# Tanh recurrence with a residual, then a gated residual scaling

A Trainium2 kernel in Tile, and a series of changes to it. Each change is traced through the code, then its result is given.

The kernel runs 256 steps of a tanh recurrence, adds each hidden state to its input, and multiplies by `factor`, which is two plus a sigmoid gate because the gated Haar transform scales every coefficient alike. For each pair of steps after the first an `XWork` forms the input product on the tensor engine from three `F32R` splits, sums it in `mixed` and `main`, stores it to DRAM and reloads it as `xw` tiles. From step 1 on the hidden-state product uses seven half-size products; the kernel's sums stand in eight PSUM banks named by tag. From step 12 on, `beside_x` runs between groups of steps: it reloads the coming sums, multiplies the next pair, scales finished steps on GpSimd and stores them. `manual_schedule` keeps the named engines in code order, while generated semaphores and the slots of each tag order the rest.

## The reference

~~~python
import numpy as np
import jax
import jax.numpy as jnp
def _softmax(x, axis=-1):
    return jax.nn.softmax(x, axis=axis)
def _gelu(x):
    return jax.nn.gelu(x, approximate=True)
def _silu(x):
    return jax.nn.silu(x)
def _sigmoid(x):
    return jax.nn.sigmoid(x)
def _layernorm(x, axis=-1, eps=1e-5):
    m = jnp.mean(x, axis=axis, keepdims=True)
    v = jnp.var(x, axis=axis, keepdims=True)
    return (x - m) / jnp.sqrt(v + eps)
def _scatter_add(tgt, idx, src, axis=0):
    return tgt.at[idx].add(src)
def _segment_sum(src, seg, n):
    return jax.ops.segment_sum(src, seg, n)
kernel_name = 'mk_cond_resid_d2_seqx_1024_8a9c8b'
def setup_inputs(seed: int = 0):
    np.random.seed(seed)
    _w = jnp.asarray
    def _rec_inputs():
        import jax
        import jax.numpy as jnp
        _rk = jax.random.key(seed)
        x = -0.000125 + 0.9999 * jax.random.normal(jax.random.fold_in(_rk, 1), (64, 256, 1024), jnp.float32)
        _lenS = 256 - jax.random.randint(jax.random.fold_in(_rk, 7), (64,), 0, max(1, 256 // 4) + 1, jnp.int32)
        _lenS2 = 256 - jax.random.randint(jax.random.fold_in(_rk, 8), (64,), 0, max(1, 256 // 4) + 1, jnp.int32)
        cond_1024 = (-0.00493535 + 1.00056 * jax.random.normal(jax.random.fold_in(_rk, 11), (64, 1024), jnp.float32))
        return x, cond_1024
    x, cond_1024 = _rec_inputs()
    def _L0_cond_setup():
        import jax, jax.numpy as jnp
        import numpy as np
        N, T, D, H = (64, 512, 1024, 1024)
        key = jax.random.key(seed)
        k1, k2, k3, k4 = jax.random.split(key, 4)
        x = jax.random.normal(k1, (N, T, D), dtype=jnp.float32)
        h0 = jax.random.normal(k2, (N, H), dtype=jnp.float32)
        Wx = jax.random.normal(k3, (D, H), dtype=jnp.float32) / np.sqrt(D)
        Wh = jax.random.normal(k4, (H, H), dtype=jnp.float32) / np.sqrt(H)
        b = jnp.zeros((H,), dtype=jnp.float32)
        return {'x': x, 'h0': h0, 'Wx': Wx, 'Wh': Wh, 'b': b}
    _L0_cond_all = _L0_cond_setup()
    _L0_cond_in = {k: v for k, v in _L0_cond_all.items() if k in ('Wx', 'Wh', 'b', )}
    del _L0_cond_all
    def _L1_cond_setup():
        import jax, jax.numpy as jnp
        import numpy as np
        INV_SQRT2 = 0.7071067811865476
        key = jax.random.key(seed)
        k1, k2, k3, k4 = jax.random.split(key, 4)
        B, N, d = (8, 4096, 1024)
        scale = 1.0 / np.sqrt(d)
        return {'v': jax.random.normal(k1, (B, N, d), dtype=jnp.float32), 'q_pool': jax.random.normal(k2, (B, d), dtype=jnp.float32), 'W1': jax.random.normal(k3, (d, d), dtype=jnp.float32) * scale, 'b1': jnp.zeros((d,), dtype=jnp.float32), 'W2': jax.random.normal(k4, (d, d), dtype=jnp.float32) * scale, 'b2': jnp.zeros((d,), dtype=jnp.float32)}
    _L1_cond_all = _L1_cond_setup()
    _L1_cond_in = {k: v for k, v in _L1_cond_all.items() if k in ('W1', 'b1', 'W2', 'b2', )}
    del _L1_cond_all
    return {
        "x": x,
        "cond_1024": cond_1024,
        "L0_cond_Wx": _L0_cond_in["Wx"],
        "L0_cond_Wh": _L0_cond_in["Wh"],
        "L0_cond_b": _L0_cond_in["b"],
        "L1_cond_W1": _L1_cond_in["W1"],
        "L1_cond_b1": _L1_cond_in["b1"],
        "L1_cond_W2": _L1_cond_in["W2"],
        "L1_cond_b2": _L1_cond_in["b2"],
    }
def reference(x, cond_1024, L0_cond_Wx, L0_cond_Wh, L0_cond_b, L1_cond_W1, L1_cond_b1, L1_cond_W2, L1_cond_b2):
    import jax
    import jax.numpy as jnp
    def _L0_cond_ref(x, h0, Wx, Wh, b):
        import jax, jax.numpy as jnp
        import numpy as np
        N, T, D, H = (64, 512, 1024, 1024)
        xW = jnp.einsum('ntd,dh->nth', x, Wx) + b
        xW_t = jnp.swapaxes(xW, 0, 1)
        def step(prev_h, xw):
            next_h = jnp.tanh(prev_h @ Wh + xw)
            return (next_h, next_h)
        _, h_t = jax.lax.scan(step, h0, xW_t)
        return jnp.swapaxes(h_t, 0, 1)
    def _L1_cond_ref(v, q_pool, W1, b1, W2, b2):
        import jax, jax.numpy as jnp
        import numpy as np
        INV_SQRT2 = 0.7071067811865476
        B, N, d = v.shape
        h = jax.nn.silu(q_pool @ W1.T + b1)
        gate = jax.nn.sigmoid(h @ W2.T + b2)[:, None, :]
        levels = int(np.log2(N))
        a = v
        details = []
        for _ in range(levels):
            e, o = (a[:, 0::2], a[:, 1::2])
            details.append((e - o) * INV_SQRT2)
            a = (e + o) * INV_SQRT2
        a = a * gate
        for dc in reversed(details):
            dc = dc * gate
            e = (a + dc) * INV_SQRT2
            o = (a - dc) * INV_SQRT2
            n = e.shape[1]
            a = jnp.stack([e, o], axis=2).reshape(B, 2 * n, d)
        return v + a
    x = x + _L0_cond_ref(x, cond_1024, L0_cond_Wx, L0_cond_Wh, L0_cond_b)
    x = x + _L1_cond_ref(x, cond_1024, L1_cond_W1, L1_cond_b1, L1_cond_W2, L1_cond_b2)
    return x
~~~

## The kernel

This version passes the check below.

~~~python
from contextlib import ExitStack
import numpy as np
import concourse.bacc as bacc
import concourse.bass as bass
import concourse.tile as tile
from concourse import mybir
from concourse._compat import with_exitstack
from concourse.bass_utils import run_bass_kernel_spmd
F32 = mybir.dt.float32
F32R = mybir.dt.float32r
I32 = mybir.dt.int32
BF16 = mybir.dt.bfloat16
AF = mybir.ActivationFunctionType
ALU = mybir.AluOpType
N, T, D = 64, 256, 1024
P = 128
R = 32
Q = P // R
B = D // P
G = N // R
F = D // Q
W = G * F
E = F // 2
KB = B // 2
S = 2
M = 3
NP = T // S
HALF = 512
HIGH = -(1 << 12)
UP = float(1 << 12)
DOWN = 1.0 / UP
WARM = 6
LATE = 3
AHEAD = 2
ALONE = LATE + B + 1
RINGS = 1024
@with_exitstack
def tile_cond_resid(
    ctx: ExitStack,
    tc: tile.TileContext,
    xT: bass.AP,
    xN: bass.AP,
    condT: bass.AP,
    wx: bass.AP,
    wh: bass.AP,
    w1T: bass.AP,
    w2T: bass.AP,
    b: bass.AP,
    b1: bass.AP,
    b2: bass.AP,
    yT: bass.AP,
):
    nc = tc.nc
    const = ctx.enter_context(tc.tile_pool(name="const", bufs=1))
    wpool = ctx.enter_context(tc.tile_pool(name="weights", bufs=B))
    slabs = ctx.enter_context(tc.tile_pool(name="slabs", bufs=AHEAD + 4))
    split = ctx.enter_context(tc.tile_pool(name="split", bufs=1))
    xwpool = ctx.enter_context(tc.tile_pool(name="xw", bufs=3))
    work = ctx.enter_context(tc.tile_pool(name="work", bufs=2))
    sums = ctx.enter_context(tc.tile_pool(name="sums", bufs=1))
    dram = ctx.enter_context(tc.tile_pool(name="dram", bufs=2, space=bass.MemoryType.DRAM))
    one_pool = ctx.enter_context(tc.tile_pool(name="acc1", bufs=1, space=bass.MemoryType.PSUM))
    pairs = {}
    def slab(name: str):
        return slabs.tile([P, D], F32, tag="slab", name=name)
    def load_x(i: int):
        pairs[i] = slab(f"x{i}")
        return nc.sync.dma_start(out=pairs[i], in_=xT[i])
    def high_bits(v, name: str):
        t = split.tile([P, D], I32, tag="high", name=name)
        nc.vector.tensor_scalar(out=t, in0=v.bitcast(I32), scalar1=HIGH, scalar2=None, op0=ALU.bitwise_and)
        return t[:].bitcast(F32)
    def sums_tile(name: str):
        return wpool.tile([P, D], F32, tag="t", bufs=3 * KB // 2, name=name)
    def load_weight(k: int):
        raw = sums_tile(f"wx{k}") if k < 3 * KB // 2 else slab(f"wx{k}")
        (nc.sync if k else nc.scalar).dma_start(out=raw, in_=wx[k])
        return raw
    def split_weight(raw, k: int) -> list:
        w0 = high_bits(raw[:], f"wx_high{k}")
        three = [wpool.tile([P, D], F32R, tag=f"wx{i}", name=f"wx{i}_{k}") for i in range(3)]
        nc.scalar.copy(three[0], w0)
        nc.vector.tensor_sub(three[1], raw, w0)
        w1 = three[1][:].bitcast(F32)
        nc.vector.scalar_tensor_tensor(out=three[2], in0=w1, scalar=-UP, in1=w0, op0=ALU.mult, op1=ALU.add)
        nc.scalar.activation(three[1], w1, AF.Copy, scale=UP)
        return three
    def load_bias(v: bass.AP, pool, tag: str, name: str):
        t = pool.tile([P, G, F], F32, tag=tag, name=name)
        for q in range(Q):
            for g in range(G):
                nc.sync.dma_start(out=t[q * R : (q + 1) * R, g, :], in_=v[q : q + 1, :].broadcast_to((R, F)))
        return t[:].rearrange("p g f -> p (g f)")
    def halves(w):
        v = w[:].rearrange("p (q c e) -> p c q e", q=Q, c=2)
        return v[:, 0], v[:, 1]
    class StrassenWeight:
        def __init__(self, raw: list):
            b11, b12, b21, b22 = ([halves(v)[c] for v in raw[r * KB : (r + 1) * KB]] for r in range(2) for c in range(2))
            self.b12 = b12
            self.sides = {1: b11, 2: b21, 3: b22, 7: b12}
        def new(self, i: int, a: list, b: list) -> None:
            out = self.sides[i] = []
            for k in range(KB):
                if k % 2 == 0:
                    two = sums_tile(f"t{i}_{k}")[:].rearrange("p (k q e) -> p k q e", k=2, q=Q)
                out.append(two[:, k % 2])
                nc.vector.tensor_sub(out[k], a[k], b[k])
        def first(self) -> None:
            self.new(5, self.b12, self.sides[1])
        def second(self) -> None:
            self.new(6, self.sides[3], self.sides[5])
        def third(self) -> None:
            b = self.sides
            for k in range(KB):
                nc.vector.tensor_sub(self.b12[k], b[3][k], self.b12[k])
        def fourth(self) -> None:
            self.new(4, self.sides[2], self.sides[6])
    def strassen_product(out, a, i: int, first: bool = False) -> None:
        for k in range(KB):
            for q in range(Q):
                nc.tensor.matmul(
                    out=out[q * R : (q + 1) * R],
                    lhsT=a[:, k * R : (k + 1) * R],
                    rhs=wh_s.sides[i][k][:, q],
                    start=first and k == 0,
                    stop=k == KB - 1,
                    skip_group_check=True,
                    tile_position=(0, q * R),
                )
    def plain_product(ps, vT, w, k: int, of=None, start: bool = True, stop: bool = True) -> None:
        for g in range(G):
            col = of(g) if of else (g * B + k) * R
            for q in range(Q):
                nc.tensor.matmul(
                    out=ps[q * R : (q + 1) * R, g * F : (g + 1) * F],
                    lhsT=vT[:, col : col + R],
                    rhs=w[:, q * F : (q + 1) * F],
                    start=start and k == 0 and g == 0,
                    stop=stop and k == B - 1,
                    skip_group_check=True,
                    tile_position=(0, q * R),
                )
    def strassen_sides(hT, t: int):
        a11, a12, a21, a22 = (hT[:, i * E : (i + 1) * E] for i in range(4))
        s = sums.tile([P, 4, E], F32, tag="s", name=f"s{t}")
        nc.vector.tensor_add(s[:, 0], a21, a22)
        nc.vector.tensor_sub(s[:, 2], a11, a21)
        nc.vector.tensor_sub(s[:, 1], s[:, 0], a11)
        nc.vector.tensor_sub(s[:, 3], a12, s[:, 1])
        return {1: a11, 2: a12, 3: s[:, 3], 4: a22, 5: s[:, 0], 6: s[:, 1], 7: s[:, 2]}
    def flat(v):
        return v[:].rearrange("p i e -> p (i e)")
    def put(xw, t: int):
        acc = bank("acc", f"acc{t}")
        nc.scalar.copy(acc, flat(xw))
        return acc
    def h_product(acc, a: dict, t: int):
        m16, m57 = (bank(f"m{i}", f"m{i}_{t}") for i in (16, 57))
        m16, m5, m7 = m16[:, :E], m57[:, :E], m57[:, E : 2 * E]
        part = [acc[:, i * E : (i + 1) * E] for i in range(3)]
        y = sums.tile([P, 4, E], F32, tag="y", name=f"y{t}")
        u = sums.tile([P, E], F32, tag="u", name=f"u{t}")
        strassen_product(m16, a[1], 1, True)
        nc.scalar.copy(y[:, 0], m16)
        strassen_product(part[0], a[2], 2) if t != S else None
        strassen_product(m5, a[5], 5, True)
        strassen_product(m16, a[6], 6)
        nc.scalar.copy(u, m16)
        strassen_product(m7, a[7], 7)
        strassen_product(part[0], a[2], 2) if t == S else None
        if t == 1:
            for k in range(B - 2, B):
                gate_block(k)
        nc.vector.tensor_add(
            y[:, 1:3], m57[:, : 2 * E].rearrange("p (i e) -> p i e", i=2), u[:].unsqueeze(1).broadcast_to((P, 2, E))
        )
        nc.vector.tensor_add(y[:, 3], m7, y[:, 1])
        strassen_product(part[2], a[4], 4)
        strassen_product(part[1], a[3], 3)
        h = work.tile([P, W], F32, tag="h", bufs=1, name=f"h{t}")
        nc.vector.tensor_add(h, acc, flat(y))
        return h
    def bank(tag: str, name: str):
        return one_pool.tile([P, HALF], F32, tag=tag, name=name)
    def x_matmul(acc, v, which: int, h: int, k: int, start=False, stop=False) -> None:
        nc.tensor.matmul(
            out=acc[h],
            lhsT=v[:, k * P : (k + 1) * P],
            rhs=wx_s[k][which][:, h * HALF : (h + 1) * HALF],
            start=start and k == 0,
            stop=stop and k == B - 1,
        )
    class XWork:
        def __init__(self, i: int):
            self.i, x = i, pairs[i]
            self.high = high_bits(x[:], f"x_high{i}")
        def split(self) -> None:
            self.low()
            self.difference()
        def low(self) -> None:
            i, x = self.i, pairs[self.i]
            self.x1 = split.tile([P, D], F32R, tag="x1", name=f"x1_{i}")
            nc.vector.tensor_sub(self.x1, x, self.high)
        def difference(self) -> None:
            i = self.i
            self.x2 = split.tile([P, D], F32R, tag="x2", name=f"x2_{i}")
            nc.vector.scalar_tensor_tensor(
                out=self.x2, in0=self.high, scalar=1.0 + DOWN, in1=pairs[i], op0=ALU.mult, op1=ALU.subtract
            )
        def cast(self) -> None:
            self.x0 = split.tile([P, D], F32R, tag="x0", name=f"x0_{self.i}")
            nc.scalar.copy(self.x0, self.high)
        def begin(self) -> None:
            self.mixed = [bank(f"mixed{h}", f"mixed{h}_{self.i}") for h in range(2)]
            self.main = [bank(f"main{h}", f"main{h}_{self.i}") for h in range(2)]
        def take_mixed(self) -> None:
            self.sum = split.tile([P, D], F32, tag="sum", name=f"sum_{self.i}")
            for h in range(2):
                s = self.sum[:, h * HALF : (h + 1) * HALF]
                nc.scalar.activation(s, self.mixed[h], AF.Copy, scale=-1.0)
                nc.gpsimd.tensor_add(s, s, b_row[:, h * HALF : (h + 1) * HALF])
        def block(self, k: int) -> None:
            for h in range(2):
                x_matmul(self.main, self.x0, 0, h, k, start=True)
            for h in range(2):
                x_matmul(self.mixed, self.x2, 2, h, k, True, True)
            for h in range(2):
                x_matmul(self.main, self.x1, 1, h, k, stop=True)
        def whole(self) -> None:
            self.begin()
            for h in range(2):
                for k in range(B):
                    x_matmul(self.mixed, self.x2, 2, h, k, True, True)
            for h in range(2):
                for k in range(B):
                    x_matmul(self.main, self.x1, 1, h, k, start=True)
            for h in range(2):
                for k in range(B):
                    x_matmul(self.main, self.x0, 0, h, k, stop=True)
        def first(self) -> None:
            self.cast()
            self.begin()
            def low() -> None:
                for k in range(B):
                    x_matmul(self.main, self.x1, 1, 0, k, start=True)
            low() if self.i == 2 else None
            for h in range(2):
                for k in range(B):
                    x_matmul(self.mixed, self.x2, 2, h, k, True, True)
            self.take_mixed()
            low() if self.i > 2 else None
        def second(self) -> None:
            for k in range(B):
                x_matmul(self.main, self.x1, 1, 1, k, start=True)
            for h in range(2):
                for k in range(B):
                    x_matmul(self.main, self.x0, 0, h, k, stop=True)
        def finish(self) -> list:
            for h in range(2):
                self.finish_half(h)
            return self.relay()
        def finish_half(self, h: int) -> None:
            v = self.sum[:, h * HALF : (h + 1) * HALF]
            nc.vector.scalar_tensor_tensor(
                out=v, in0=self.main[h], scalar=1.0 + DOWN, in1=v, op0=ALU.mult, op1=ALU.add
            )
        def relay(self) -> list:
            return self.reload(self.store()[0])
        def store(self):
            d = dram.tile([P, D], F32, tag="sum_d", name=f"sum_d{self.i}")
            return d, nc.sync.dma_start(out=d, in_=self.sum)
        def reload(self, d, late: bool = False) -> list:
            d = d[:].rearrange("(s g m) (q f) -> s q m g f", s=S, g=G, q=Q)
            xw = []
            for s in range(S):
                name = f"xw{self.i * S + s}"
                if late and (self.i * S + s) % 4 == 3:
                    t = const.tile([P, 4, E], F32, tag="h0T", name=name)
                else:
                    t = xwpool.tile([P, 4, E], F32, tag="xw", name=name)
                for q in range(Q):
                    nc.sync.dma_start(
                        out=t[q * R : (q + 1) * R].rearrange("m (g c) e -> m g (c e)", g=G), in_=d[s, q]
                    )
                xw.append(t)
            return xw
    h0T = const.tile([P, W], F32, tag="h0T", name="h0T")
    b_row = const.tile([P, D], F32, tag="b_row", name="b_row")
    wx_raw = [load_weight(0)]
    pairs[0] = slab("x0")
    for part in (slice(0, 2 * P), slice(2 * P, D)):
        nc.sync.dma_start(out=pairs[0][:, part], in_=xT[0][:, part])
        if part.start == 0:
            wx_raw.append(load_weight(1))
    load_x(1)
    wx_raw += [load_weight(k) for k in range(2, B)]
    nc.sync.dma_start(out=h0T, in_=condT)
    wx_s, wh_raw = [], []
    for k in range(B):
        wh_raw.append(wpool.tile([P, D], F32, tag="wh", name=f"wh_{k}"))
        nc.sync.dma_start(out=wh_raw[k], in_=wh[k])
    b_n = load_bias(b.rearrange("o (q f) -> (o q) f", q=Q), xwpool, "xw", "b_n")
    nc.sync.dma_start(out=b_row, in_=b.broadcast_to((P, D)))
    load_x(2)
    ctx.enter_context(tc.manual_schedule(engines={mybir.EngineType.PE}))
    in_order = ExitStack()
    in_order.enter_context(tc.manual_schedule(engines={mybir.EngineType.DVE, mybir.EngineType.Activation}))
    idle = const.tile([P, W], BF16, tag="spare", name="idle")
    nc.vector.memset(idle, 0.0)
    for _ in range(WARM):
        nc.tensor.matmul(out=bank("m16", "unused"), lhsT=idle[:, :P], rhs=idle, start=True, stop=True)
    acc, acc1, gate_ps = bank("acc", "acc0"), bank("m57", "acc1_raw"), bank("gate", "gate_ps1")
    def x_block(k: int) -> None:
        for s, ps in enumerate((acc, acc1)):
            plain_product(ps, pairs[0], wx_raw[k], k, lambda g: (k * S + s) * N + g * R, stop=s == 1)
    def h_block(k: int) -> None:
        plain_product(acc, h0T, wh_raw[k], k, start=False)
    w1 = []
    def load_w1(k: int) -> None:
        w1.append(sums_tile(f"w1_{k}") if k < 3 * KB // 2 else slab(f"w1_{k}"))
        nc.sync.dma_start(out=w1[k], in_=w1T[k])
    def split_block(k: int) -> None:
        wx_s.append(split_weight(wx_raw[k], k))
    def gate_block(k: int) -> None:
        plain_product(gate_ps, h0T, w1[k], k)
    for k in range(B):
        x_block(k)
        split_block(k)
        if k == 0:
            now = XWork(1)
            now.split()
            now.cast()
            now.begin()
        if k in (3, 5):
            now.block(k // 4)
    for k in range(B):
        load_w1(k)
    for k in range(B):
        h_block(k)
    b1_n = load_bias(b1, const, "spare", "b1_n")
    def gate_hidden(z):
        tc.keep_in_program_order(nc.vector.tensor_add(z, gate_ps, z))
        s = work.tile([P, W], F32, tag="h", bufs=1, name="s1")
        nc.scalar.activation(s, z, AF.Sigmoid)
        nc.vector.tensor_mul(s, s, z)
        g1T = const.tile([P, W], F32, tag="factor", name="g1T")
        nc.vector.transpose(g1T, s)
        return g1T
    def gate_factor(z):
        nc.vector.tensor_add(z, gate_ps, z)
        nc.scalar.activation(z, z, AF.Sigmoid)
        factor = const.tile([P, W], F32, tag="factor", name="factor")
        nc.vector.transpose(factor, z)
        nc.vector.tensor_scalar_add(factor, factor, 2.0)
        return factor
    def blocks(v):
        return v[:].rearrange("p (g b m) -> p g b m", g=G, b=B)
    def x_step(t: int):
        x = pairs[t // S][:].rearrange("p (b s g m) -> p s g b m", b=B, s=S, g=G)
        return x[:, t % S]
    def of_step(x, s: int):
        return x[:].rearrange("p (b s g m) -> p s g b m", b=B, s=S, g=G)[:, s]
    def scale(x, s: int) -> None:
        nc.gpsimd.tensor_mul(of_step(x, s), of_step(x, s), blocks(factor))
    h = work.tile([P, W], F32, tag="h", bufs=1, name="h0")
    nc.vector.tensor_add(h, acc, b_n)
    kept, again, factor = [], [], None
    for t in range(ALONE):
        i, s = divmod(t, S)
        if s == 0 and t:
            xw = xw_next
        if t:
            h = h_product(acc, sides, t)
        hT = work.tile([P, W], F32, tag="hT", name=f"hT{t}")
        nc.scalar.activation(h, h, AF.Tanh)
        nc.vector.transpose(hT, h)
        sides = strassen_sides(hT, t)
        if t == 0:
            acc = bank("acc", "acc1")
            nc.vector.tensor_add(acc, acc1, b_n)
            for k in range(2, B):
                if k == B - 1:
                    for j in range(4):
                        gate_block(j)
                now.block(k)
            now.take_mixed()
            for k in range(4, B - 2):
                gate_block(k)
            later = XWork(2)
            wh_s = StrassenWeight(wh_raw)
            wh_s.first()
            wh_s.second()
            wh_s.third()
            wh_s.fourth()
            xw_next = now.finish()
            later.split()
        elif s == 0:
            acc = put(xw[1], t + 1)
            now.second()
            later = XWork(i + 2)
            later.split()
            xw_next = now.finish()
        if s == 1 and t + 1 < ALONE:
            now = later
            now.first()
            acc = put(xw_next[0], t + 1)
        if t == 1:
            in_order.close()
        if t == 2:
            g1T = gate_hidden(b1_n)
            b2_n = load_bias(b2, const, "h0T", "b2_n")
        x = pairs[i]
        if t == 0:
            hT0 = hT
        elif t == 1:
            for r, v in enumerate((hT0, hT)):
                tc.keep_in_program_order(nc.gpsimd.tensor_add(of_step(x, r), of_step(x, r), blocks(v)))
        elif t + 1 < ALONE:
            nc.gpsimd.tensor_add(of_step(x, s), of_step(x, s), blocks(hT))
        if LATE <= t < LATE + B:
            k = t - LATE
            if k == 0:
                gate_ps = bank("gate", "gate_ps2")
            w2 = slab(f"w2_{k}")
            nc.sync.dma_start(out=w2, in_=w2T[k])
            plain_product(gate_ps, g1T, w2, k)
            if k == B - 1:
                factor = gate_factor(b2_n)
        if t + 1 == ALONE:
            break
        if factor is not None:
            scale(x, s)
        elif s == S - 1:
            kept.append(dram.tile([P, D], F32, tag="kept", bufs=(LATE + B) // S, name=f"kept{i}"))
            nc.sync.dma_start(out=kept[i], in_=x)
        if s == S - 1:
            del pairs[i]
        if s == S - 1 or t + 2 == ALONE:
            load_x(i + 3)
    ctx.enter_context(
        tc.manual_schedule(
            engines={
                mybir.EngineType.DVE,
                mybir.EngineType.Activation,
                mybir.EngineType.Pool,
                mybir.EngineType.SP,
            }
        )
    )
    xws = {ALONE // S: xw_next}
    def quad(v, j: int):
        return v[:, j * E : (j + 1) * E]
    def put_part(t: int, j: int):
        part = bank(("acc", "m57", "gate")[j], f"acc{t}_{j}")[:, :E]
        nc.scalar.copy(part, xws[t // S][t % S][:, j])
        return part
    def residual(t: int, hT) -> None:
        v = x_step(t)
        nc.vector.tensor_add(v, v, blocks(hT))
    def not_ahead_of(dma, ins) -> None:
        tc.add_manual_dep(
            dma.ins,
            ins.ins.name,
            mybir.DependencyInfo(mybir.DependencyClass.Sync, mybir.DependencyReason.DATA),
            reason="transfers stay out of the products of h",
        )
    def store_y(i: int) -> None:
        nc.sync.dma_start(out=yT[i], in_=pairs.pop(i))
    groups = [M] * ((T - ALONE) // M - 1) + [(T - ALONE) % M + M]
    done = [ALONE // S - 1]
    loaded = [i + 3]
    def load_next() -> None:
        k = loaded[0] + 1
        if k > done[0] + 5:
            return
        if k < NP:
            load_x(k)
        elif k == NP:
            ends.append(slab("ends"))
            nc.sync.dma_start(out=ends[0][:, :W], in_=xN)
        loaded[0] = k
    def store_done(t: int) -> None:
        while (done[0] + 1) * S <= t + 1:
            store_y(done[0])
            done[0] += 1
    def beside_x(t: int, later, coming, scaled: list, end: int, mark):
        if later:
            d, dma = later.store()
            not_ahead_of(dma, mark)
        fresh = loaded[0] < NP
        load_next()
        if later:
            xws[later.i] = later.reload(d, True)
        now, half = coming, len(scaled) // 2
        many = now.i + 1 < NP and now.i <= end // S
        now.whole()
        residual(t, hT)
        for r in scaled[: half + 1]:
            scale(pairs[r // S], r % S)
        if many:
            store_done(scaled[half])
            load_next()
        now.take_mixed()
        if mark:
            accs[:] = [put_part(t + 1, j) for j in range(3)]
        def prepare():
            if now.i + 1 == NP:
                return None
            nxt = XWork(now.i + 1)
            nxt.difference()
            nxt.low()
            return nxt
        nxt = prepare()
        if not fresh and not factors:
            x_n, factor_n = ends[0][:, :W], ends[0][:, W:]
            nc.vector.transpose(factor_n, factor)
            nc.vector.tensor_mul(x_n, x_n, factor_n)
            factors.append(factor_n)
        now.finish_half(0)
        now.finish_half(1)
        for r in scaled[half + 1 :]:
            scale(pairs[r // S], r % S)
        kept_step()
        if now.i <= end // S:
            d, _ = now.store()
            store_done(t)
            xws[now.i] = now.reload(d, True)
            if many:
                now = nxt
                now.cast()
                now.whole()
                now.take_mixed()
                nxt = prepare()
                now.finish_half(0)
                now.finish_half(1)
                return now, nxt
            return None, nxt
        store_done(t)
        return now, nxt
    again = []
    def kept_step() -> None:
        n, odd = divmod(gaps[0], 2)
        gaps[0] += 1
        def at(v, n: int):
            return v[n // S].rearrange("p (b s n) -> p s b n", b=B, s=S)[:, n % S]
        if n > S * len(kept):
            return
        if odd and again:
            v = again[0][:].rearrange("p (b g m) -> p g b m", b=B, g=G)
            nc.gpsimd.tensor_mul(v, v, blocks(factor))
        if not odd:
            if again:
                v = again.pop()[:].rearrange("p (b n) -> p b n", b=B)
                nc.sync.dma_start(out=at(yT, n - 1), in_=v)
            if n < S * len(kept):
                again.append(const.tile([P, W], F32, tag="spare", name=f"again{n}"))
                v = again[0][:].rearrange("p (b n) -> p b n", b=B)
                nc.sync.dma_start(out=v, in_=at(kept, n))
    accs = [put_part(ALONE, j) for j in range(3)]
    ends, factors, gaps = [], [], [0]
    later.cast()
    later, coming = beside_x(t, None, later, [t], t + groups[0], None)
    first = ALONE
    for t in range(ALONE, T):
        i, s = divmod(t, S)
        final = t == T - 1
        last_of_group = t == first + groups[0] - 1
        xw = xws[i][s]
        m16, m5, m7 = (bank(tag, f"{tag}_h{t}")[:, :E] for tag in ("m16", "main0", "main1"))
        y = sums.tile([P, 4, E], F32, tag="y", name=f"y{t}")
        u = sums.tile([P, E], F32, tag="u", name=f"u{t}")
        h = work.tile([P, W], F32, tag="h", bufs=1, name=f"h{t}")
        hT = None if final else work.tile([P, W], F32, tag="hT", name=f"hT{t}")
        nxt = [None] * 3
        def tanh(j: int) -> None:
            nc.scalar.activation(quad(h, j), quad(h, j), AF.Tanh)
        def transpose(j: int) -> None:
            if not final:
                nc.vector.transpose(quad(hT, j), quad(h, j))
        def put_next(j: int) -> None:
            if not last_of_group:
                nxt[j] = put_part(t + 1, j)
        def times_factor(v: slice) -> None:
            nc.vector.tensor_mul(h[:, v], h[:, v], ends[0][:, W + v.start : W + v.stop])
        def plus_x(v: slice) -> None:
            nc.vector.tensor_add(h[:, v], h[:, v], ends[0][:, v])
            nc.sync.dma_start(out=yT[i][:, W + v.start : W + v.stop], in_=h[:, v])
        strassen_product(m16, sides[1], 1, True)
        nc.scalar.copy(y[:, 0], m16)
        if t == first and coming is not None:
            coming.cast()
        strassen_product(accs[2], sides[4], 4)
        strassen_product(accs[0], sides[2], 2)
        strassen_product(m5, sides[5], 5, True)
        nc.vector.tensor_add(quad(h, 0), accs[0], y[:, 0])
        tanh(0)
        nc.vector.tensor_add(y[:, 3], m5, xw[:, 3])
        transpose(0)
        if final:
            times_factor(slice(0, E))
            plus_x(slice(0, E))
        elif t > T - 4:
            v = x_step(t - 1)
            nc.vector.tensor_mul(v, v, blocks(factor))
            store_y(i - 1) if t == T - S else None
        put_next(0)
        strassen_product(m16, sides[6], 6)
        mark = nc.scalar.copy(u, m16)
        nc.vector.tensor_add(y[:, 3], y[:, 3], u)
        nc.vector.tensor_add(y[:, 2], accs[2], u)
        put_next(2)
        strassen_product(m7, sides[7], 7, True)
        for o in (3, 2):
            nc.vector.tensor_add(quad(h, o), m7, y[:, o])
        tanh(3)
        tanh(2)
        nc.vector.tensor_add(y[:, 1], m5, u)
        transpose(3)
        strassen_product(accs[1], sides[3], 3)
        nc.vector.tensor_add(quad(h, 1), accs[1], y[:, 1])
        tanh(1)
        if final:
            times_factor(slice(F, W))
            times_factor(slice(E, F))
            plus_x(slice(E, F))
            plus_x(slice(F, W))
            break
        transpose(2)
        put_next(1)
        transpose(1)
        sides = strassen_sides(hT, t)
        accs = nxt
        if t == T - 2:
            last = slab("last")
            residual(t, hT)
            nc.vector.tensor_mul(blocks(last[:, :W]), x_step(t), blocks(factor))
            nc.sync.dma_start(out=yT[i][:, :W], in_=last[:, :W])
        elif last_of_group:
            group = range(first, t + 1)
            first = t + 1
            del groups[0]
            later, coming = beside_x(t, later, coming, list(group), t + groups[0], mark)
        else:
            residual(t, hT)
def kernel(x, cond_1024, L0_cond_Wx, L0_cond_Wh, L0_cond_b, L1_cond_W1, L1_cond_b1, L1_cond_W2, L1_cond_b2):
    def laid(a):
        return np.ascontiguousarray(np.asarray(a))
    def rows(w):
        return laid(np.asarray(w).reshape(Q, B, R, D).transpose(1, 0, 2, 3)).reshape(B, P, D)
    ins = {
        "xT": laid(np.asarray(x).reshape(N, NP, S, Q, B, R).transpose(1, 3, 5, 4, 2, 0)).reshape(NP, P, B * S * N),
        "xN": laid(np.asarray(x)[:, -1].reshape(G, R, Q, F).transpose(2, 1, 0, 3)).reshape(P, W),
        "condT": laid(np.asarray(cond_1024).reshape(G, R, Q, B, R).transpose(2, 4, 0, 3, 1)).reshape(P, W),
        "wx": rows(L0_cond_Wx),
        "wh": rows(L0_cond_Wh),
        "w1T": rows(np.asarray(L1_cond_W1).T),
        "w2T": rows(np.asarray(L1_cond_W2).T),
        "b": laid(L0_cond_b).reshape(1, D),
        "b1": laid(L1_cond_b1).reshape(Q, F),
        "b2": laid(L1_cond_b2).reshape(Q, F),
    }
    nc = bacc.Bacc("TRN2", target_bir_lowering=False, num_devices=1, dynamic_dma_scratch_size=RINGS)
    args = [nc.dram_tensor(name, a.shape, F32, kind="ExternalInput").ap() for name, a in ins.items()]
    args.append(nc.dram_tensor("yT", (NP, P, B * S * N), F32, kind="ExternalOutput").ap())
    with tile.TileContext(nc) as tc:
        tile_cond_resid(tc, *args)
    r = run_bass_kernel_spmd(nc, [ins], core_ids=[0])
    yT = r.results[0]["yT"]
    y = np.empty((G, R, NP, S, Q, B, R), np.float32)
    y[:, :, :-1] = yT[:-1].reshape(NP - 1, Q, R, B, S, G, R).transpose(5, 6, 0, 4, 1, 3, 2)
    y[:, :, -1] = yT[-1].reshape(Q, R, S, G, B, R).transpose(3, 5, 2, 0, 4, 1)
    y = y.reshape(N, T, D)
    y[:, -1] = yT[-1].reshape(Q, R, S, G, F)[:, :, 1].transpose(2, 1, 0, 3).reshape(N, D)
    return y
~~~

## The check

Each version is built for the chip and then run in the instruction-level simulator with its race detector on. The run must end, and the outputs must be finite and agree with the reference within bounds. A version can fail by a data race (a PSUM bank conflict among them), a semaphore race, a deadlock, NaN or inf, wrong values, a read of memory that it has not written, or a refusal by the build. The simulator fills memory that was never written with NaN and refuses most reads of bytes that still belong to an earlier tile. Tile gives a tile its slot at its first write; tiles of one tag take their slots in the order in which the code first writes them, while other ready work may be reordered; a deadlock over slots is found when the kernel is built.

## Change 1, to the kernel above

~~~diff
--- before.py
+++ after.py
@@ -23,7 +23,7 @@
 E = F // 2
 KB = B // 2
 S = 2
-M = 3
+M = 2
 NP = T // S
 HALF = 512
 HIGH = -(1 << 12)
@@ -34,6 +34,8 @@
 AHEAD = 2
 ALONE = LATE + B + 1
 RINGS = 1024
+BLOCK = 256
+PLACE = 60
 @with_exitstack
 def tile_cond_resid(
     ctx: ExitStack,
@@ -227,7 +229,7 @@
                 x_matmul(self.mixed, self.x2, 2, h, k, True, True)
             for h in range(2):
                 x_matmul(self.main, self.x1, 1, h, k, stop=True)
-        def whole(self) -> None:
+        def whole(self, aligned: bool = False) -> None:
             self.begin()
             for h in range(2):
                 for k in range(B):
@@ -237,6 +239,8 @@
                     x_matmul(self.main, self.x1, 1, h, k, start=True)
             for h in range(2):
                 for k in range(B):
+                    if aligned and h == 1 and k == B - 2:
+                        nc.tensor.addr_align(BLOCK, PLACE)
                     x_matmul(self.main, self.x0, 0, h, k, stop=True)
         def first(self) -> None:
             self.cast()
@@ -467,7 +471,7 @@
         )
     def store_y(i: int) -> None:
         nc.sync.dma_start(out=yT[i], in_=pairs.pop(i))
-    groups = [M] * ((T - ALONE) // M - 1) + [(T - ALONE) % M + M]
+    groups = [M] * ((T - ALONE) // M - 2) + [(T - ALONE) % M + 2 * M]
     done = [ALONE // S - 1]
     loaded = [i + 3]
     def load_next() -> None:
@@ -494,7 +498,7 @@
             xws[later.i] = later.reload(d, True)
         now, half = coming, len(scaled) // 2
         many = now.i + 1 < NP and now.i <= end // S
-        now.whole()
+        now.whole(not many)
         residual(t, hT)
         for r in scaled[: half + 1]:
             scale(pairs[r // S], r % S)
~~~

The change sets `M` to 2, recomputes `groups` so that the last one is longer, and places an `addr_align` among the last `x0` matmuls of `whole` when `many` is false. Two things are to be checked: whether every step from `ALONE` to `T` finds its `xws` tile reloaded before `put_part` reads it, and whether `addr_align` leaves the accumulation into `main` and the order on the tensor engine intact.

`groups` becomes 120 twos and one four, 244 steps from t = 12. At the start `xws` holds pair 6, for steps 12 and 13. The call at t = 11 multiplies `XWork(7)`; 7 <= 13 // 2 is false, so it comes back as `later`. Each call at t = 2n - 1 then has `later.i` = n and runs `xws[later.i] = later.reload(d, True)` before `put_part(t + 1, j)`, so steps 2n and 2n + 1 find their tiles. At t = 251, n is 126 and `end` is 255: 127 <= 127 holds, pair 127 is reloaded in the same call, and steps 252 to 255 are served. Steps 252 to 254 take the three `xw` slots and 255 takes `h0T`.

`many` is false in all 121 calls, so `addr_align` always stands in `main[1]`'s group, after k = 5 and before k = 6 of `x0`. It takes two numbers and no tile. The engine is in `manual_schedule`, so the matmuls keep their order; the only `start` on `main[1]` came with `x1` at k = 0, so k = 6 and 7 still add.

Verdict: it passes the check.

Result: the version passed the check.

## Change 2, to the kernel above

~~~diff
--- before.py
+++ after.py
@@ -26,6 +26,7 @@
 M = 3
 NP = T // S
 HALF = 512
+HP = P // 2
 HIGH = -(1 << 12)
 UP = float(1 << 12)
 DOWN = 1.0 / UP
@@ -229,15 +230,23 @@
                 x_matmul(self.main, self.x1, 1, h, k, stop=True)
         def whole(self) -> None:
             self.begin()
-            for h in range(2):
-                for k in range(B):
-                    x_matmul(self.mixed, self.x2, 2, h, k, True, True)
-            for h in range(2):
-                for k in range(B):
-                    x_matmul(self.main, self.x1, 1, h, k, start=True)
-            for h in range(2):
-                for k in range(B):
-                    x_matmul(self.main, self.x0, 0, h, k, stop=True)
+            for turned in range(2):
+                for acc, v, which in ((self.mixed, self.x2, 2), (self.main, self.x1, 1), (self.main, self.x0, 0)):
+                    for k in range(B):
+                        for r in range(2):
+                            h = r ^ turned
+                            rows = slice(r * HP, (r + 1) * HP)
+                            nc.tensor.matmul(
+                                out=acc[h],
+                                lhsT=v[rows, k * P : (k + 1) * P],
+                                rhs=wx_s[k][which][rows, h * HALF : (h + 1) * HALF],
+                                start=not turned and k == 0 and which > 0,
+                                stop=turned == 1 and k == B - 1 and which != 1,
+                                skip_group_check=True,
+                                tile_position=(r * HP, 0),
+                            )
+                    if not turned and which != 1:
+                        nc.scalar.copy(turn, acc[1][:1, :1])
         def first(self) -> None:
             self.cast()
             self.begin()
@@ -557,6 +566,7 @@
                 again.append(const.tile([P, W], F32, tag="spare", name=f"again{n}"))
                 v = again[0][:].rearrange("p (b n) -> p b n", b=B)
                 nc.sync.dma_start(out=v, in_=at(kept, n))
+    turn = const.tile([1, 1], F32, tag="turn", name="turn")
     accs = [put_part(ALONE, j) for j in range(3)]
     ends, factors, gaps = [], [], [0]
     later.cast()
~~~

The change rewrites `whole` so that each contraction runs as two 64-row tiles that swap banks between two passes, with a scalar copy into `turn` between them. Two things are to be checked: whether the copy of `acc[1]` keeps matmuls of different row tiles from writing one bank at the same time, and whether `start` clears each bank of `mixed` and `main` exactly once, before its first sum.

In the first pass `h = r ^ turned` sends rows 0–63 to bank 0 and rows 64–127 to bank 1; the second pass swaps them. Within a pass each row tile stays on its own bank. Between the two passes over a pair of banks, `nc.scalar.copy(turn, acc[1][:1, :1])` reads the bank after its last matmul, k = 7 and r = 1, once for `mixed` and once for `main` after `x0`. The turned matmul with k = 0 and r = 0 overwrites what the copy read, so the tensor engine waits for the scalar engine, which waited for that last matmul. The Trainium skill's TensorE page has matmuls complete in program order, so the r = 0 writes to `acc[0]` are finished too, and the turned r = 1 matmul is issued behind the waiting one.

`start` needs `not turned`, k = 0 and `which > 0`. That gives two for `mixed` and two for `main`, one per bank, each on the bank's first matmul. `x0` and the whole second pass carry none, so rows 0–63 and 64–127 add into one sum.

Verdict: it passes the check.

Result: the version passed the check.

## Change 3, on top of change 1

~~~diff
--- before.py
+++ after.py
@@ -542,7 +542,14 @@
             return None, nxt
         store_done(t)
         return now, nxt
-    again = []
+    again, flows = [], [0]
+    def flow() -> None:
+        if gaps[0] <= S * len(kept) + 2 or t + M >= T:
+            return
+        n = flows[0]
+        flows[0] += 1
+        v = const.tile([P, W], F32, tag="spare", name=f"flow{n}")
+        nc.sync.dma_start(out=v, in_=wx[n % B][:, :W])
     def kept_step() -> None:
         n, odd = divmod(gaps[0], 2)
         gaps[0] += 1
@@ -594,6 +601,7 @@
         nc.scalar.copy(y[:, 0], m16)
         if t == first and coming is not None:
             coming.cast()
+        flow()
         strassen_product(accs[2], sides[4], 4)
         strassen_product(accs[0], sides[2], 2)
         strassen_product(m5, sides[5], 5, True)
@@ -609,12 +617,14 @@
             nc.vector.tensor_mul(v, v, blocks(factor))
             store_y(i - 1) if t == T - S else None
         put_next(0)
+        flow()
         strassen_product(m16, sides[6], 6)
         mark = nc.scalar.copy(u, m16)
         nc.vector.tensor_add(y[:, 3], y[:, 3], u)
         nc.vector.tensor_add(y[:, 2], accs[2], u)
         put_next(2)
         strassen_product(m7, sides[7], 7, True)
+        flow()
         for o in (3, 2):
             nc.vector.tensor_add(quad(h, o), m7, y[:, o])
         tanh(3)
~~~

The change adds `flow`, called up to three times a step, which loads part of `wx` into a fresh tile of the tag `spare` once `gaps[0]` exceeds `S * len(kept) + 2`. Two things are to be checked: whether no `again` tile still has accesses to come when `flow` asks for the one `spare` slot, and whether each `flow` tile, which nothing reads, gives up its slot to the next.

`kept` grows at t = 1, 3, 5, 7 and 9, so it has five entries and `flow` passes its guard once `gaps[0]` exceeds 12. `kept_step` runs once per `beside_x`: the call that sees 2n loads `again{n}`, the call with 2n + 1 scales it, and the call with 2n + 2 stores it. At t = 35 it sees 12, loads `again6` and leaves 13. At t = 36 the first `flow` asks for the only `spare` slot, while the scaling and the store of `again6` are written at t = 37 and t = 39.

SP is in `manual_schedule`, so its transfers keep code order and the load of `flow0` stands ahead of that store. The load waits for the slot, the slot for the store, and the store for the load in front of it: the circle is closed. Behind the same load stands `later.store()` of t = 37, so the one `sum` slot stays with `XWork(19)` and `take_mixed` of `XWork(20)` cannot write.

The second place is never reached: `flow0` never gets a slot to give up.

Verdict: it deadlocks.

Result: the version deadlocked.

~~~text
DeadlockException: Deadlock detected!
Tile flow0_7336 (needed by I-7337, InstDMACopy from kernel.py::552) is waiting for a slot of tag 'spare' of pool 'const' (bufs=1); all of that tag's slots are held by again6_7307.
Tile sum_20_7685 (needed by I-7686, InstActivation from kernel.py::223) is waiting for a slot of tag 'sum' of pool 'split' (bufs=1); all of that tag's slots are held by sum_19_7287.
If the tiles on a line above must be live at the same time, raise bufs= for their tag or give some of them another tag.
  line 680, in kernel: with tile.TileContext(nc) as tc:
~~~

## Change 4, on top of change 1

~~~diff
--- before.py
+++ after.py
@@ -542,7 +542,14 @@
             return None, nxt
         store_done(t)
         return now, nxt
-    again = []
+    again, flows = [], [0]
+    def flow() -> None:
+        if gaps[0] <= 2 * S * len(kept) + 4 or t + M >= T:
+            return
+        n = flows[0]
+        flows[0] += 1
+        v = const.tile([P, W], F32, tag="spare", name=f"flow{n}")
+        nc.sync.dma_start(out=v, in_=wx[n % B][:, :W])
     def kept_step() -> None:
         n, odd = divmod(gaps[0], 2)
         gaps[0] += 1
@@ -594,6 +601,7 @@
         nc.scalar.copy(y[:, 0], m16)
         if t == first and coming is not None:
             coming.cast()
+        flow()
         strassen_product(accs[2], sides[4], 4)
         strassen_product(accs[0], sides[2], 2)
         strassen_product(m5, sides[5], 5, True)
@@ -609,12 +617,14 @@
             nc.vector.tensor_mul(v, v, blocks(factor))
             store_y(i - 1) if t == T - S else None
         put_next(0)
+        flow()
         strassen_product(m16, sides[6], 6)
         mark = nc.scalar.copy(u, m16)
         nc.vector.tensor_add(y[:, 3], y[:, 3], u)
         nc.vector.tensor_add(y[:, 2], accs[2], u)
         put_next(2)
         strassen_product(m7, sides[7], 7, True)
+        flow()
         for o in (3, 2):
             nc.vector.tensor_add(quad(h, o), m7, y[:, o])
         tanh(3)
~~~

The change adds `flow`, called up to three times a step, which loads part of `wx` into a fresh tile of the tag `spare` once `gaps[0]` exceeds `2 * S * len(kept) + 4`. Two things are to be checked: whether each `flow` tile, which nothing reads, gives up its slot to the next, and whether the last `again` tile has been stored before the first `flow` tile is written.

A tile's slot is released when all its accessors are done. A `flow` tile has one accessor, the `nc.sync.dma_start` that fills it, so the next `flow` load waits for its slot only until the previous transfer completes. That transfer stands earlier on SP and needs nothing that is queued behind it. The source `wx[n % B][:, :W]` is 128 rows of 512 values, the shape of the tile. From t = 60 to t = 253 there are three such loads a step, and `t + M >= T` stops them at t = 254.

`kept` has five entries, so the guard opens when `gaps[0]` exceeds 24. `kept_step` loads `again{n}` at count 2n, scales it at 2n + 1 and stores it at 2n + 2. The last tile, `again9`, is loaded at 18 and stored at 20, in the call at t = 51; from 22 on the function returns early. The count reaches 25 at t = 59, so `flow0` is written at t = 60. Every access to `again9` stands ahead of it in code, and its load waits for that store to release the slot.

Verdict: it passes the check.

Result: the version passed the check.

## Change 5, on top of change 2

~~~diff
--- before.py
+++ after.py
@@ -184,6 +184,13 @@
         return h
     def bank(tag: str, name: str):
         return one_pool.tile([P, HALF], F32, tag=tag, name=name)
+    def in_turn(later, sooner) -> None:
+        tc.add_manual_dep(
+            later.ins,
+            sooner.ins.name,
+            mybir.DependencyInfo(mybir.DependencyClass.Sync, mybir.DependencyReason.DATA),
+            reason="two row tiles write one bank in turn",
+        )
     def x_matmul(acc, v, which: int, h: int, k: int, start=False, stop=False) -> None:
         nc.tensor.matmul(
             out=acc[h],
@@ -230,13 +237,14 @@
                 x_matmul(self.main, self.x1, 1, h, k, stop=True)
         def whole(self) -> None:
             self.begin()
+            ended = {}
             for turned in range(2):
                 for acc, v, which in ((self.mixed, self.x2, 2), (self.main, self.x1, 1), (self.main, self.x0, 0)):
                     for k in range(B):
                         for r in range(2):
                             h = r ^ turned
                             rows = slice(r * HP, (r + 1) * HP)
-                            nc.tensor.matmul(
+                            ins = nc.tensor.matmul(
                                 out=acc[h],
                                 lhsT=v[rows, k * P : (k + 1) * P],
                                 rhs=wx_s[k][which][rows, h * HALF : (h + 1) * HALF],
@@ -245,8 +253,9 @@
                                 skip_group_check=True,
                                 tile_position=(r * HP, 0),
                             )
-                    if not turned and which != 1:
-                        nc.scalar.copy(turn, acc[1][:1, :1])
+                            if turned and k == 0 and r == 0 and which > 0:
+                                in_turn(ins, ended[which // 2])
+                    ended[which // 2] = ins
         def first(self) -> None:
             self.cast()
             self.begin()
@@ -566,7 +575,6 @@
                 again.append(const.tile([P, W], F32, tag="spare", name=f"again{n}"))
                 v = again[0][:].rearrange("p (b n) -> p b n", b=B)
                 nc.sync.dma_start(out=v, in_=at(kept, n))
-    turn = const.tile([1, 1], F32, tag="turn", name="turn")
     accs = [put_part(ALONE, j) for j in range(3)]
     ends, factors, gaps = [], [], [0]
     later.cast()
~~~

The change removes the copies into `turn` and instead has `in_turn` add a manual dependency from the first matmul of a turned group to a recorded matmul in `ended`. Two things are to be checked: whether `ended[which // 2]` holds the last earlier matmul into the same banks at each call, and whether a dependency between two tensor-engine instructions keeps row tiles from writing one bank together.

In the first pass `ended[which // 2] = ins` records the last matmul of each group, k = 7 and r = 1. `which` 2 uses key 1; 1 and 0 share key 0, where `x0` overwrites `x1`. When the turned pass begins, key 1 is the last write to `mixed[1]` and key 0 the last to `main[1]`, so the recorded instructions are the intended ones.

Both ends of each edge are on the tensor engine. The turned matmul with k = 0 and r = 0 writes `mixed[1]` from rows 0–63; the recorded one wrote it from rows 64–127. The scheduler already tracks that pair as write after write, and it emits a wait only where a needed tick is ahead of what the engine has observed. Between two matmuls it keeps queue order only, so no semaphore wait appears, and with the copies gone no other engine touches `mixed[1]` between the passes.

The Trainium skill's PSUM page forbids two row tiles on one bank at once and leaves the synchronisation to software. The 32 `main` matmuls in between put time between the writes on a chip, but the race detector counts waits: the two writes to `mixed[1]` race.

Verdict: it fails with a data race.

Result: the version failed with a data race.

~~~text
PsumBankConflict: PSUM bank conflict (core 0): PE WRITE(mixed1_7_2620) and the earlier PE WRITE(mixed1_7_2620) both use PSUM bank 5, partitions 0-31, and nothing orders them: the earlier instruction is PE instruction #1868 and engine PE is only synchronized with PE instructions through #1852. PSUM collision: two Tensor Engine matmuls from different row tiles (stationary operands at SBUF partitions 64 and 0, tiling mode 64x128) write the same PSUM bank quadrant (partitions 0-127 and 0-127) without ordering. The PE array runs different row tiles of one tiling mode concurrently; on trn2 this is NRT error 1004 (PSUM_COLLISION) at 4 or more fp32 columns per matmul and silently wrong sums at 1-2 columns. Order the two with a semaphore wait, or put them on different banks. (neuron-cc's scheduler fences such pairs, in a pass concourse does not run; Tile serializes the accesses to each PSUM bank.)
[cut]
~~~

## Change 6, on top of change 2

This one passes the check and is taken as given; later changes start from it.

~~~diff
--- before.py
+++ after.py
@@ -184,6 +184,13 @@
         return h
     def bank(tag: str, name: str):
         return one_pool.tile([P, HALF], F32, tag=tag, name=name)
+    def in_turn(later, sooner) -> None:
+        tc.add_manual_dep(
+            later.ins,
+            sooner.ins.name,
+            mybir.DependencyInfo(mybir.DependencyClass.Sync, mybir.DependencyReason.DATA),
+            reason="two row tiles write one bank in turn",
+        )
     def x_matmul(acc, v, which: int, h: int, k: int, start=False, stop=False) -> None:
         nc.tensor.matmul(
             out=acc[h],
~~~

## Change 7, on top of change 6

~~~diff
--- before.py
+++ after.py
@@ -237,13 +237,14 @@
                 x_matmul(self.main, self.x1, 1, h, k, stop=True)
         def whole(self) -> None:
             self.begin()
+            ended = {}
             for turned in range(2):
                 for acc, v, which in ((self.mixed, self.x2, 2), (self.main, self.x1, 1), (self.main, self.x0, 0)):
                     for k in range(B):
                         for r in range(2):
                             h = r ^ turned
                             rows = slice(r * HP, (r + 1) * HP)
-                            nc.tensor.matmul(
+                            ins = nc.tensor.matmul(
                                 out=acc[h],
                                 lhsT=v[rows, k * P : (k + 1) * P],
                                 rhs=wx_s[k][which][rows, h * HALF : (h + 1) * HALF],
@@ -252,8 +253,9 @@
                                 skip_group_check=True,
                                 tile_position=(r * HP, 0),
                             )
-                    if not turned and which != 1:
-                        nc.scalar.copy(turn, acc[1][:1, :1])
+                            if turned and k == 0 and r == 0 and which > 0:
+                                in_turn(ins, ended[which // 2])
+                    ended[which // 2] = ins
         def first(self) -> None:
             self.cast()
             self.begin()
~~~

The change replaces the copies into `turn` with manual dependencies that `in_turn` adds between matmuls recorded in `ended`, and keeps the `turn` tile, which is no longer written. Two things are to be checked: whether the unwritten, unread `turn` tile is accepted by the build, and whether each dependency holds a turned group until the other row tile's last write to its bank has finished.

`turn = const.tile([1, 1], F32, tag="turn", name="turn")` remains, but no instruction now writes or reads it. A tile receives its slot at its first write, so this one takes none, holds none and waits for none; the tag is its own. The build has nothing to refuse there.

In the first pass row tile 1 (rows 64–127) writes `mixed[1]` eight times, and its k = 7 matmul is stored in `ended[1]`. Then come 32 matmuls into `main`. The turned pass opens with row tile 0 (rows 0–63) writing `mixed[1]`, and `in_turn` ties it to `ended[1]`. Both instructions belong to the tensor engine, whose order is already fixed by `manual_schedule`. Between two tensor-engine instructions Tile keeps queue order only and generates no wait for the edge, so the dependency orders issue, not the end of the write.

Row tiles of one tiling mode run concurrently, and nothing else touches the bank between the two. The distance of 32 matmuls separates them in time on a chip, yet it is no synchronisation for the race detector: the two writes to `mixed[1]` are a data race.

Verdict: it fails with a data race.

Result: the version failed with a data race.

~~~text
PsumBankConflict: PSUM bank conflict (core 0): PE WRITE(mixed1_7_2621) and the earlier PE WRITE(mixed1_7_2621) both use PSUM bank 5, partitions 0-31, and nothing orders them: the earlier instruction is PE instruction #1868 and engine PE is only synchronized with PE instructions through #1852. PSUM collision: two Tensor Engine matmuls from different row tiles (stationary operands at SBUF partitions 64 and 0, tiling mode 64x128) write the same PSUM bank quadrant (partitions 0-127 and 0-127) without ordering. The PE array runs different row tiles of one tiling mode concurrently; on trn2 this is NRT error 1004 (PSUM_COLLISION) at 4 or more fp32 columns per matmul and silently wrong sums at 1-2 columns. Order the two with a semaphore wait, or put them on different banks. (neuron-cc's scheduler fences such pairs, in a pass concourse does not run; Tile serializes the accesses to each PSUM bank.)
[cut]
~~~
